# A change to a kernel

A Trainium2 kernel in raw Bass. Each change is traced through the code before it is run; then its result is given, and at the end why.

## The inputs

From the reference program:

~~~python
kernel_name = 'mk_sandwich_d1_jaxref_r8_7fdab2'
_drawn_inputs = setup_inputs
def setup_inputs(seed: int=0):
    np.random.seed(seed)
    _w = jnp.asarray
    def _L0_attn_setup():
        import jax, jax.numpy as jnp
        import numpy as np
        B, T, C, R = (8, 128, 128, 64)
        EPS = 1e-05
        key = jax.random.key(seed)
        ks = jax.random.split(key, 8)
        x = jax.random.normal(ks[0], (B, T, C), dtype=jnp.float32)
        W_attn = jax.random.normal(ks[1], (3 * C, C), dtype=jnp.float32) * 0.02
        W_proj = jax.random.normal(ks[2], (C, C), dtype=jnp.float32) * 0.02
        lora_attn_A = jax.random.normal(ks[3], (C, R), dtype=jnp.float32) * 0.02
        lora_attn_B = jax.random.normal(ks[4], (R, 3 * C), dtype=jnp.float32) * 0.02
        lora_proj_A = jax.random.normal(ks[5], (C, R), dtype=jnp.float32) * 0.02
        lora_proj_B = jax.random.normal(ks[6], (R, C), dtype=jnp.float32) * 0.02
        bn_gamma = jnp.ones((3 * C,), dtype=jnp.float32)
        bn_beta = jnp.zeros((3 * C,), dtype=jnp.float32)
        return {'x': x, 'W_attn': W_attn, 'W_proj': W_proj, 'lora_attn_A': lora_attn_A, 'lora_attn_B': lora_attn_B, 'lora_proj_A': lora_proj_A, 'lora_proj_B': lora_proj_B, 'bn_gamma': bn_gamma, 'bn_beta': bn_beta}
    _L0_attn_in = _L0_attn_setup()
    def _L0_ffn_setup():
        import jax, jax.numpy as jnp
        import numpy as np
        E = 16
        F_C = 2.0
        D = 128
        I = 4 * D
        IS = 2 * D
        B, S = (4, 128)
        key = jax.random.key(seed)
        ks = jax.random.split(key, 8)
        w = 0.02
        return {'hidden_states': jax.random.normal(ks[0], (B, S, D), dtype=jnp.float32), 'gate_w': jax.random.normal(ks[1], (E, D), dtype=jnp.float32) * w, 'Wg': jax.random.normal(ks[2], (E, I, D), dtype=jnp.float32) * w, 'Wu': jax.random.normal(ks[3], (E, I, D), dtype=jnp.float32) * w, 'Wd': jax.random.normal(ks[4], (E, D, I), dtype=jnp.float32) * w, 'Sg': jax.random.normal(ks[5], (IS, D), dtype=jnp.float32) * w, 'Su': jax.random.normal(ks[6], (IS, D), dtype=jnp.float32) * w, 'Sd': jax.random.normal(ks[7], (D, IS), dtype=jnp.float32) * w}
    _L0_ffn_in = _L0_ffn_setup()
    _d = {'L0_attn_x': _L0_attn_in['x'], 'L0_attn_W_attn': _L0_attn_in['W_attn'], 'L0_attn_W_proj': _L0_attn_in['W_proj'], 'L0_attn_lora_attn_A': _L0_attn_in['lora_attn_A'], 'L0_attn_lora_attn_B': _L0_attn_in['lora_attn_B'], 'L0_attn_lora_proj_A': _L0_attn_in['lora_proj_A'], 'L0_attn_lora_proj_B': _L0_attn_in['lora_proj_B'], 'L0_attn_bn_gamma': _L0_attn_in['bn_gamma'], 'L0_attn_bn_beta': _L0_attn_in['bn_beta'], 'L0_ffn_gate_w': _L0_ffn_in['gate_w'], 'L0_ffn_Wg': _L0_ffn_in['Wg'], 'L0_ffn_Wu': _L0_ffn_in['Wu'], 'L0_ffn_Wd': _L0_ffn_in['Wd'], 'L0_ffn_Sg': _L0_ffn_in['Sg'], 'L0_ffn_Su': _L0_ffn_in['Su'], 'L0_ffn_Sd': _L0_ffn_in['Sd']}
    _x0 = _d['L0_attn_x']
    _d['L0_attn_x'] = jax.random.normal(jax.random.fold_in(jax.random.key(seed), 1), (16, 256, 128), dtype=_x0.dtype)
    del _x0
    return _d
def setup_inputs(seed=0):
    import zlib
    import numpy as np
    out = dict(_drawn_inputs(seed))
    spreads = {'L0_attn_bn_gamma': (1.0, 0.2), 'L0_attn_bn_beta': (0.0, 0.1)}
    factors = {}
    for name, (base, spread) in spreads.items():
        noise = np.random.default_rng([zlib.crc32(name.encode()), seed]).standard_normal(out[name].shape)
        drawn = base * np.exp(spread * noise) if base else spread * noise
        out[name] = jnp.asarray(drawn.astype(out[name].dtype))
    for name, factor in factors.items():
        out[name] = (out[name] * factor).astype(out[name].dtype)
    return out
~~~

## The kernel

This version passes the check below. Parts that the changes do not touch are left out, as marked.

~~~python
from contextlib import ExitStack
import concourse.bass as bass
from concourse import mybir
F32 = mybir.dt.float32
BF16 = mybir.dt.bfloat16
F16 = mybir.dt.float16
I32 = mybir.dt.int32
ALU = mybir.AluOpType
ACT = mybir.ActivationFunctionType
AX = mybir.AxisListType.X
P = 128
EPS = 1e-5
MASKED = -1.0e30
ds = bass.ds
def pipeline(eng, body, steps, lo, hi, turn=2):
    for n in range(lo):
        body(n // turn, n % turn)
    with eng.Fori(lo // turn, hi // turn) as h:
        for k in range(turn):
            body(h, k)
    for n in range(hi, steps):
        body(n // turn, n % turn)
def stage(h, k, behind, count, turn=2):
    n = turn * h + k - behind
    if isinstance(n, int) and not 0 <= n < count:
        return None
    return n, h + (k - behind) // turn, (k - behind) % turn
def need(eng, semaphore, value):
    if not isinstance(value, int) or value > 0:
        eng.wait_ge(semaphore, value)
def build(nc, x, low_rank_in, attn_w_in, ffn_w_in, w_experts, out):
    TOK = x.shape[0]
    D = x.shape[1]
    NT = TOK // P
    B = TOK // 256
    R = low_rank_in.shape[0]
    E = w_experts.shape[0]
    CAP = TOK * 2 // E
    NS = CAP // P
    IC = w_experts.shape[2] // (3 * P)
    GU = 2 * IC * P
    SC = (ffn_w_in.shape[1] - E) // (3 * P)
    NG = TOK // 512
    NCH = TOK // P
    ROW = D + E
    DIGITS = 15
    FOUR_BIT = 21
    LEFT = (2 * DIGITS - 2 - FOUR_BIT) // 2 + 1
    UPPER = DIGITS - 8
    SIGNED = 3
    UP64 = 2.0 ** 64
    SCALE = float(D) ** -0.5
    W_UP = 64.0
    XB, OB, AHEAD = 4, 4, 4
    assert D == P and CAP == 512 and E * 8 == P and NCH * E == 512 and NG * 2 == DIGITS + 1
    table = nc.dram_tensor("token_table", [TOK, ROW], F32, kind="Internal").ap()
    SHARES = ((0, 1), (2, 3), (4, 5), (6, 7), (8, 9), (10, 11), (12, 14), (13, 15))
    NPL = len(SHARES)
    planes = [nc.dram_tensor(f"ffn_plane{m}", [TOK, D], F32, kind="Internal").ap() for m in range(NPL)]
    def plane_of(n):
        return [m for m in range(NPL) if n in SHARES[m]][0]
    def opens(n):
        return n == SHARES[plane_of(n)][0]
    def written_before(n):
        share = SHARES[plane_of(n)]
        return share[share.index(n) - 1]
    def closing(m):
        return SHARES[m][-1]
    with ExitStack() as ctx:
        def sb(name, shape, dt=F32):
            return ctx.enter_context(nc.sbuf_tensor(name, shape, dt))
        def sem(name):
            return ctx.enter_context(nc.semaphore(name))
        bank = [ctx.enter_context(nc.psum_tensor(f"bank{i}", [P, 512], F32)) for i in range(8)]
        x_sb = sb("x_sb", [P, NT, D])
        xT = sb("xT", [P, TOK])
# ... lines 77 to 80 left out
        before = sb("before", [P, P], F16)
# ... lines 82 to 150 left out
        sg, su = ffn_w[:, 0:SC * P], ffn_w[:, SC * P:2 * SC * P]
        sd = ffn_w[:, 2 * SC * P:3 * SC * P].rearrange("p (c d) -> p c d", d=D)
# ... lines 153 to 189 left out
        sgelu, sup = early[:, 0:SC, :], early[:, SC:2 * SC, :]
        shid = early[:, 2 * SC:4 * SC, :].rearrange("p (k c) n -> p k c n", k=2)
        hsum = xn[:, :, :, :].rearrange("p g i d -> p (g i d)")[:, 0:TOK].rearrange("p (t d) -> p t d", d=D)
# ... lines 193 to 203 left out
        hid = sb("hid", [P, 2, IC, CAP])
        eo = sb("eo", [P, OB, NS, D])
# ... lines 206 to 265 left out
        sh_gate_done = sem("sh_gate_done")
        sh_up_done = sem("sh_up_done")
        sh_gelu = sem("sh_gelu")
        sh_up = sem("sh_up")
        sh_hid = sem("sh_hid")
        sh_out_done = sem("sh_out_done")
        sh_out_copied = sem("sh_out_copied")
# ... lines 273 to 312 left out
        PER_MAX, PER_IDX = 2, 3
        PLACES = 4
        FIRST, PER = 12, 3
        SOFT = ((0, 3 * NT // 4), (3 * NT // 4, NT))
        SOFT_STEP = B + 3
        A_STEPS, A_LO, A_HI = B + 7, 8, B - 2
        def expert(n):
            return n if 0 <= n < E else None
        x_v = x.rearrange("(t q) d -> q t d", q=P)
        out_v = out.rearrange("(t q) d -> q t d", q=P)
        planes_v = [a.rearrange("(q t) d -> q t d", q=P) for a in planes]
        table_v = table.rearrange("(t q) r -> q t r", q=P)
        zeros = hid[:, 0, 0:2, :].rearrange("p c n -> p (c n)")
        LAST = ((0, 4), (4, 12), (12, 20), (20, 28), (28, 32))
        LAST_LOADS = ((0, 4), (4, 12), (12, 20), (20, 32))
        ON_POOL = (0, 2, 3, 6, 7, 10)
        def normed(g, i, width):
            return xn[:, ds(g, 1), i, 0:width].rearrange("p a d -> p (a d)")
        block = ctx.enter_context(nc.Block())
        @block.sync
        def _(sp):
            for g in range(NG):
                if g >= 4:
                    sp.wait_ge(x_loaded[g % 4], 16 * (g // 4))
                sp.dma_start(x_sb[:, 4 * g:4 * g + 4, :], x_v[:, 4 * g:4 * g + 4, :]).then_inc(x_loaded[g % 4], 16)
            for e in range(2):
# ... lines 339 to 341 left out
            def load_now(n, k):
                need(sp, vals_done, n - 1)
                sp.dma_start(xT_now[:, k, :], xT[:, ds(256 * n, 256)]).then_inc(xT_now_loaded[k], 16)
            def body(h, k):
                if s := stage(h, k, -1, B):
                    load_now(s[0], s[2])
                if s := stage(h, k, 4, B):
                    n, _, kk = s
                    sp.wait_ge(xr_ready, n + 1)
                    sp.dma_start(table_v[:, ds(2 * n, 2), 0:D], xr[:, kk, :, :]).then_inc(xr_stored[kk], 16)
                if s := stage(h, k, 5, B):
                    n, _, kk = s
                    sp.wait_ge(xrT_ready, n + 1)
                    sp.dma_start(xT[:, ds(256 * n, 256)], xrT[:, kk, :]).then_inc(xrT_kept[kk], 16)
            def zero(m, lo, hi):
                rows = planes[m].rearrange("(q r) d -> q (r d)", q=P).rearrange("q (b n) -> q b n", n=1024)
                sp.dma_start(rows[:, lo:hi, :], zeros.unsqueeze(1).to_broadcast([P, hi - lo, 1024])).then_inc(zeroed, 16)
            sp.wait_ge(xT_ready, NG)
            load_now(0, 0)
            pipeline(sp, body, A_STEPS, A_LO, A_HI)
# ... lines 362 to 371 left out
            def load_plane(m):
                n, k = closing(m), m % 2
                sp.wait_ge(scattered[n % OB], 16 * NS * (n // OB + 1))
                need(sp, plane_added, 4 * (m - 1))
                for seg in range(4):
                    t = slice(8 * seg, 8 * seg + 8)
                    sp.dma_start(arrived[k][:, t, :], planes_v[m][:, t, :]).then_inc(plane_loaded[k][seg], 16)
# ... lines 379 to 396 left out
            for g in range(NG):
# ... lines 398 to 400 left out
                sp.dma_start(out_v[:, 4 * g:4 * g + 4, :], x_sb[:, 4 * g:4 * g + 4, :]).then_inc(stored, 16)
            sp.wait_ge(stored, 16 * NG)
        @block.gpsimd
        def _(pool):
            done = [0]
            def step(ins):
                done[0] += 1
                ins.then_inc(consts_step, 1)
                pool.wait_ge(consts_step, done[0])
            def diagonal(tile, value, base, fill_where=ALU.not_equal):
                return nc.gpsimd.affine_select(out=tile, in_=tile, compare_op=fill_where, fill=value, base=base,
                                               pattern=[[-1, tile.shape[-1]]], channel_multiplier=1)
# ... lines 413 to 422 left out
            def first(h, k):
                if s := stage(h, k, 0, NG):
                    g = s[0]
                    pool.wait_ge(ln1_var, g + 1)
                    need(pool, ln1_done_act, 2 * (g - 1))
                    nc.gpsimd.tensor_tensor(rstd[:, k, :], veps[:, k, :], neg_half[:, 0:4],
                                            ALU.pow).then_inc(ln1_rstd, 1)
# ... lines 430 to 461 left out
            def body(h, k):
                if s := stage(h, k, 1, B):
# ... lines 464 to 467 left out
                    for j in range(2):
                        nc.gpsimd.tensor_scalar(eps_psum2[:, kk, j:j + 1], psums[:, kk, j:j + 1], psums[:, kk, j:j + 1], EPS,
                                                ALU.mult, ALU.mult).then_inc(psums_squared, 1)
                if s := stage(h, k, 4, B):
                    n, hh, kk = s
# ... lines 473 to 480 left out
                    nc.gpsimd.tensor_tensor(xr[:, kk, :, :], xr[:, kk, :, :],
                                            rstd2[:, 1 - kk, 2:4].unsqueeze(2).to_broadcast([P, 2, D]),
                                            ALU.mult).then_inc(xr_ready, 1)
                if s := stage(h, k, 2, B + 2):
                    n, _, kk = s
# ... lines 486 to 489 left out
                        pool.sem_inc(pool_waited, 1)
                        nc.gpsimd.tensor_tensor(veps2[:, kk, 0:2], square_sum[:, kk, :], eps_psum2[:, kk, :],
                                                ALU.add).then_inc(f_var, 1)
                        pool.wait_ge(f_var, n + 1)
                    pool.wait_ge(norm_var, n + 1)
                    need(pool, xr_ready, n - 2)
                    nc.gpsimd.tensor_tensor(rstd2[:, kk, :], veps2[:, kk, :], neg_half[:, 0:4],
                                            ALU.pow).then_inc(norm_pow, 1)
            pipeline(pool, body, A_STEPS, A_LO, A_HI)
            with pool.Fori(0, NG // 2) as h:
                for k in range(2):
                    g = 2 * h + k
                    for c in range(SC):
                        pool.wait_ge(sh_gelu, SC * g + c + 1)
                        pool.wait_ge(sh_up, SC * g + c + 1)
                        nc.gpsimd.tensor_tensor(shid[:, k, c, :], sgelu[:, c, :], sup[:, c, :],
                                                ALU.mult).then_inc(sh_hid, 1)
            def gather(n):
                k = n % XB
                pool.wait_ge(idx_step, PER_IDX * (n + 1))
                if n >= XB:
                    pool.wait_ge(xg_turned, n - XB + 1)
                    pool.wait_ge(kept, n - XB + 1)
                pool.sem_inc(pool_waited, 1)
                for t in range(NS):
                    nc.gpsimd.indirect_dma_start(
                        out=xg[:, k, t, :], out_offset=None, in_=table[:, :],
                        in_offset=bass.IndirectOffsetOnAxis(ap=idx[:, n, t:t + 1], axis=0)).then_inc(gathered[k], 16)
            def scatter(n):
# ... lines 519 to 529 left out
                for t in range(NS):
                    if n == E - 1:
                        pool.wait_ge(tail_scaled, t + 1)
                    nc.gpsimd.indirect_dma_start(
                        out=planes[plane_of(n)][:, :],
                        out_offset=bass.IndirectOffsetOnAxis(ap=place[:, n, t:t + 1], axis=0),
                        in_=eo[:, k, t, :], in_offset=None,
                        compute_op=ALU.bypass if opens(n) else ALU.add).then_inc(scattered[k], 16)
            for b in range(2):
                pool.wait_ge(xr_stored[b], 16 * (B // 2))
# ... lines 540 to 546 left out
            def last_shift(n):
                lo, hi = LAST[n]
                pool.wait_ge(fin_var, n + 1)
                nc.gpsimd.tensor_tensor(fin_rstd[:, lo:hi], fin_veps[:, lo:hi], neg_half[:, 0:hi - lo],
                                        ALU.pow).then_inc(fin_pow, 1)
                nc.gpsimd.tensor_scalar(fin_minus[:, lo:hi], fin_mv[:, lo:hi, 0], -1.0, None, ALU.mult).then_inc(fin_pow, 1)
                pool.wait_ge(fin_pow, 2 * n + 2)
                nc.gpsimd.tensor_tensor(fin_less[:, lo:hi], fin_minus[:, lo:hi], fin_rstd[:, lo:hi],
                                        ALU.mult).then_inc(fin_shift, 1)
            def last_adds(n):
                lo, hi = LAST[n]
                for p in range(lo // 2, hi // 2):
                    if p in ON_POOL:
                        pool.wait_ge(fin_normed, 2 * p + 2)
                        t = slice(2 * p, 2 * p + 2)
                        nc.gpsimd.tensor_tensor(x_sb[:, t, :], x_sb[:, t, :], hsum[:, t, :],
                                                ALU.add).then_inc(fin_ready_pool, 1)
# ... lines 564 to 568 left out
        def _(pe):
# ... lines 570 to 628 left out
            nc.tensor.matmul(bank[4][:, 0:1], wns[:, 1, :], bn[:, 7, 0:1], start=True, stop=True).then_inc(fold_pe, 1)
            pe.wait_ge(xT_ready, NG)
            pe.wait_ge(ffn_loaded, 16)
            def body(h, k):
# ... lines 633 to 695 left out
            def turn_queries(n):
                need(pe, z_copied, n)
                need(pe, xrT_ready, n - 6)
                nc.tensor.matmul(bank[0][:, 0:256], mix[:, :], xT[:, ds(256 * n, 256)],
                                 start=True, stop=True).then_inc(z_done, 1)
# ... lines 701 to 704 left out
            for p in range(2):
                pe.wait_ge(soft_dve[p], 5)
            for a in range(4):
                last = nc.tensor.transpose(bank[0][:, a * P:(a + 1) * P],
                                           score[:, 8 * a:8 * a + 8, :].rearrange("p t e -> p (t e)"), ident[:, :])
            last.then_inc(score_turned, 1)
            for b in range(2):
                pe.wait_ge(xrT_kept[b], 16 * (B // 2))
            pe.wait_ge(consts_ready, 2)
            def out_half(g, a):
                if a == 0:
                    pe.wait_ge(sh_hid, SC * (g + 1))
                    need(pe, sh_out_copied, g)
                for j in range(2 * a, 2 * a + 2):
                    for c in range(SC):
                        last = nc.tensor.matmul(bank[5][:, j * D:(j + 1) * D],
                                                shid[:, g % 2, c, j * P:(j + 1) * P], sd[:, c, :],
                                                start=c == 0, stop=c == SC - 1)
                if a == 1:
                    last.then_inc(sh_out_done, 1)
            def sum_counts(i):
                pe.wait_ge(counted, i + 1)
                if i >= SIGNED:
                    pe.wait_ge(counted_act, i - SIGNED + 1)
                nc.tensor.matmul(bank[6][:, 0:7], same_expert[:, :], count[:, :],
                                 start=True, stop=True).then_inc(counts_summed, 1)
            def shared(g):
                for c in range(SC):
                    if SC * g + c == DIGITS:
                        pe.wait_ge(rank_dve, 1)
                        nc.tensor.transpose(bank[0][:, 0:E], least_wide[0:E, :], ident[0:E, 0:E]).then_inc(rank_pe, 1)
                    if g < NG:
                        cols = slice(512 * g, 512 * g + 512)
                        need(pe, sh_gelu, SC * (g - 1) + c + 1)
                        nc.tensor.matmul(bank[1 + c][:, :], sg[:, c * P:(c + 1) * P], xT[:, cols],
                                         start=True, stop=True).then_inc(sh_gate_done, 1)
                        need(pe, sh_up, SC * (g - 1) + c + 1)
                        nc.tensor.matmul(bank[3 + c][:, :], su[:, c * P:(c + 1) * P], xT[:, cols],
                                         start=True, stop=True).then_inc(sh_up_done, 1)
                        if SC * g + c < DIGITS:
                            sum_counts(SC * g + c)
                    if g >= 1:
                        out_half(g - 1, c)
            for g in range(NG):
                shared(g)
            pe.wait_ge(rank_dve, 6)
            for i, a in enumerate((above_sum, equal_sum)):
                nc.tensor.matmul(bank[7][:, i * E:(i + 1) * E], before[:, :], a[:, :, 31], start=True, stop=True)
            nc.tensor.matmul(bank[7][:, 2 * E:3 * E], ones16[:, :], above_sum[:, :, 31],
                             start=True, stop=True).then_inc(rank_pe, 1)
            pe.wait_ge(rank_dve, 11)
            base_wide = chunk_base[:, :].unsqueeze(2).to_broadcast([P, E, 32])
            for i, a in enumerate((above_sum[:, :, :], equal_taken[:, :, :], base_wide)):
                last = nc.tensor.matmul(bank[0][:, :].rearrange("p (e j) -> p e j", j=32), differ[:, :], a,
                                        start=i == 0, stop=i == 2)
            last.then_inc(rank_pe, 1)
            for i, a in enumerate((above_sum[:, :, 31], equal_taken[:, :, 31], chunk_base[:, :])):
                last = nc.tensor.matmul(bank[6][:, 0:E], shift[:, :], a, start=i == 0, stop=i == 2)
            last.then_inc(rank_pe, 1)
            pe.wait_ge(rank_dve, 12)
            pe.wait_ge(rank_act, 1)
            def look_up(n):
                pe.wait_ge(started_ready, n + 1)
                if n >= 1:
                    pe.wait_ge(idx_step, PER_IDX * n)
                for t in range(NS):
                    last = nc.tensor.matmul(bank[0][:, t * 33:t * 33 + 33], started[:, n % 2, t * P:(t + 1) * P],
                                            rank_steps[:, n, :], start=True, stop=True)
                last.then_inc(looked_up, 1)
            def turn_tokens(n):
                k = n % XB
                pe.wait_ge(gathered[k], 16 * NS * (n // XB + 1))
                if n >= 1:
                    pe.wait_ge(xgT_lo_ready, n)
                for t in range(NS):
                    last = nc.tensor.transpose(bank[1][:, t * P:(t + 1) * P], xg[:, k, t, 0:D], ident[:, :])
                last.then_inc(xg_turned, 1)
            def product(dst, k, c):
                cols = slice(c * P, (c + 1) * P)
                nc.tensor.matmul(dst, w_gu_hi[:, k, cols], xgT_hi[:, k, :], start=True, stop=False)
                nc.tensor.matmul(dst, w_gu_hi[:, k, cols], xgT_lo[:, k, :], start=False, stop=False)
                return nc.tensor.matmul(dst, w_gu_lo[:, k, cols], xgT_hi[:, k, :], start=False, stop=True)
            def gate_up(n, c):
                if c == 0:
                    pe.wait_ge(gu_lo_ready, n + 1)
                    pe.wait_ge(gu_hi_ready, n + 1)
                    pe.wait_ge(xgT_hi_ready, n + 1)
                    pe.wait_ge(xgT_lo_ready, n + 1)
                need(pe, gelu_done, IC * n + c - 1)
                product(bank[2 + c % 2][:, :], n % 2, c).then_inc(gate_done, 1)
                need(pe, hid_done, IC * n + c - 1)
                product(bank[4 + c % 2][:, :], n % 2, IC + c).then_inc(up_done, 1)
# ... lines 797 to 802 left out
                for t in range(NS):
                    made = bank[2 + t][:, 0:D] if tail else bank[6 + k][:, t * D:(t + 1) * D]
                    for c in range(IC):
                        last = nc.tensor.matmul(made, hid[:, k, c, t * P:(t + 1) * P],
                                                w_down[:, k, c * P:(c + 1) * P], start=c == 0, stop=c == IC - 1)
                    if tail:
                        last.then_inc(tail_done, 1)
                if not tail:
                    last.then_inc(eo_done, 1)
            for n in range(AHEAD + 1):
                look_up(n)
            shared(NG)
            turn_tokens(0)
            for n in range(E + 1):
                if n < E:
                    gate_up(n, 0)
                if n >= 1:
                    down(n - 1)
                if n < E:
                    gate_up(n, 1)
                if n + 1 < E:
# ... lines 824 to 832 left out
            def sum_before(b):
                if b % 2 == 0:
                    pe.wait_ge(plane_added, 4 * (NPL - 2) + b // 2 + 1)
                nc.tensor.matmul(bank[b][:, :], ident[:, :], hsum[:, 4 * b:4 * b + 4, :], start=True, stop=False)
# ... lines 837 to 844 left out
        def _(act):
# ... lines 846 to 848 left out
            def prepare(part):
                if part == 0:
                    act.wait_ge(prep_pe, 2)
                    nc.scalar.activation(wm_raw[:, :], bank[3][:, 0:384], ACT.Copy).then_inc(prep_act, 1)
                    nc.scalar.activation(wmp[:, :], bank[4][:, 0:D], ACT.Copy).then_inc(prep_act, 1)
                elif part == 1:
                    act.wait_ge(prep_pe, 4)
                    nc.scalar.activation(wmT[:, :].rearrange("p (r k) -> p k r", k=3),
                                         bank[5][:, 0:384].rearrange("p (k r) -> p k r", k=3),
                                         ACT.Copy).then_inc(prep_act, 1)
                    nc.scalar.activation(wmpT[:, :], bank[6][:, 0:P], ACT.Copy).then_inc(prep_act, 1)
                else:
                    act.wait_ge(prep_pe, 6)
                    nc.scalar.activation(wn[:, :, :], bank[3][:, 0:384].rearrange("p (k r) -> p k r", k=3),
                                         ACT.Copy).then_inc(prep_act, 1)
                    nc.scalar.activation(p2T_raw[:, :], bank[4][:, 0:D], ACT.Copy).then_inc(prep_act, 1)
            def first_norm(h, k):
                if s := stage(h, k, 0, NG):
# ... lines 867 to 874 left out
                if s := stage(h, k, 1, NG):
                    g, _, kk = s
                    act.wait_ge(ln1_turned, g + 1)
                    nc.scalar.activation(xT[:, ds(512 * g, 512)], bank[kk][:, :], ACT.Copy).then_inc(xT_ready, 1)
                    if isinstance(g, int) and g < 2:
                        prepare(g + 1)
            pipeline(act, first_norm, NG + 1, 4, NG)
            def body(h, k):
                s0 = stage(h, k, 0, B)
                if s := stage(h, k, 1, B):
                    n, _, kk = s
                    act.wait_ge(probs_turned, n + 1)
                    need(act, f_done, n - 1)
                    nc.scalar.activation(probsT[:, kk, :], bank[3][:, 0:384], ACT.Copy).then_inc(probsT_ready, 1)
                if s := stage(h, k, -1, B):
                    copy_queries(s[0], s[2])
# ... lines 891 to 899 left out
                if s := stage(h, k, 5, B):
# ... lines 901 to 903 left out
                    need(act, xrT_kept[kk], 16 * hh)
                    nc.scalar.activation(xrT[:, kk, :], bank[0][:, 256:512], ACT.Copy).then_inc(xrT_ready, 1)
                if s := stage(h, k, 2, B):
                    n, _, kk = s
# ... lines 908 to 916 left out
            def soft_exponents(p):
                act.wait_ge(soft_dve[p], 2)
                lo, hi = SOFT[p]
                nc.scalar.activation(logit[:, lo:hi, :], logit[:, lo:hi, :], ACT.Exp).then_inc(soft_exp[p], 1)
            def copy_queries(n, k):
                act.wait_ge(z_done, n + 1)
                need(act, scores_done, n - 1)
                nc.scalar.activation(zT[:, k, :], bank[0][:, 0:256], ACT.Identity,
                                     bias=mix_bias[:, 0:1]).then_inc(z_copied, 1)
# ... lines 926 to 929 left out
            act.wait_ge(score_turned, 1)
            nc.scalar.activation(by_expert[:, :], bank[0][:, :], ACT.Copy).then_inc(by_expert_ready, 1)
            def count_signs(i):
                k = i % 2
                act.wait_ge(search_step, FIRST + PER * i)
                nc.scalar.activation(below[:, :], cand[:, k, 3:4].bitcast(F32), ACT.Copy, scale=UP64).then_inc(below_ready, 1)
                act.wait_ge(below_ready, i - SIGNED + 1)
                nc.scalar.activation(signs[:, :], by_expert[:, :], ACT.Sign, bias=below[:, 0:1],
                                     scale=UP64 * (1.0 - 2.0 ** -24), accum_out=count[:, 2:3]).then_inc(counted_act, 1)
            def shared(g):
                if g < NG:
                    for c in range(SC):
                        if SIGNED <= SC * g + c < DIGITS:
                            count_signs(SC * g + c)
                        act.wait_ge(sh_gate_done, SC * g + c + 1)
                        need(act, sh_hid, SC * (g - 1) + c + 1)
                        nc.scalar.activation(sgelu[:, c, :], bank[1 + c][:, :], ACT.Gelu).then_inc(sh_gelu, 1)
                        act.wait_ge(sh_up_done, SC * g + c + 1)
                        nc.scalar.activation(sup[:, c, :], bank[3 + c][:, :], ACT.Copy).then_inc(sh_up, 1)
                if g >= 1:
                    act.wait_ge(sh_out_done, g)
                    nc.scalar.activation(hsum[:, 4 * (g - 1):4 * g, :], bank[5][:, :].rearrange("p (j d) -> p j d", d=D),
                                         ACT.Copy).then_inc(sh_out_copied, 1)
            for g in range(NG):
                shared(g)
            def weights_hi(n):
                k = n % 2
                act.wait_ge(gu_loaded[k], 16 * (n // 2 + 1))
                need(act, up_done, IC * (n - 1))
                nc.scalar.activation(w_gu_hi[:, k, :], w_gu[:, k, :], ACT.Copy, scale=W_UP).then_inc(gu_hi_ready, 1)
            def tokens_hi(n):
                act.wait_ge(xg_turned, n + 1)
                need(act, up_done, IC * (n - 1))
                nc.scalar.activation(xgT_hi[:, n % 2, :], bank[1][:, :], ACT.Copy).then_inc(xgT_hi_ready, 1)
            def gelus(n, c):
                act.wait_ge(gate_done, IC * n + c + 1)
                need(act, hid_done, IC * n + c - 1)
                nc.scalar.activation(gelu[:, c % 2, :], bank[2 + c % 2][:, :], ACT.Gelu,
                                     scale=1.0 / W_UP).then_inc(gelu_done, 1)
            weights_hi(0)
            act.wait_ge(rank_pe, 3)
            nc.scalar.activation(rank_steps[:, :, 0:32], bank[0][:, :].rearrange("p (e j) -> p e j", j=32),
                                 ACT.Copy).then_inc(rank_act, 1)
            shared(NG)
            tokens_hi(0)
            for n in range(E):
                gelus(n, 0)
                if n + 1 < E:
                    weights_hi(n + 1)
                gelus(n, 1)
                if n + 1 < E:
                    tokens_hi(n + 1)
                gelus(n, 2)
                gelus(n, 3)
# ... lines 984 to 989 left out
        def _(dve):
# ... lines 991 to 994 left out
            def stats(h, j, k):
# ... lines 996 to 1007 left out
                dve.wait_ge(ln1_step, 2 + LN1 * (g + 1))
                nc.vector.tensor_scalar(veps[:, k, :], mv[:, k, :, 1], EPS, None, ALU.add).then_inc(ln1_var, 1)
                if before_this:
                    shift_and_norm(g - 1, 1 - k, 1)
            def shift_and_norm(g, k, i):
                if i == 0:
                    dve.wait_ge(ln1_rstd, g + 1)
                    need(dve, ln1_done_act, 2 * (g - 1))
                    nc.vector.scalar_tensor_tensor(out=shiftm[:, k, :], in0=mv[:, k, :, 0], scalar=-1.0,
                                                   in1=rstd[:, k, :], op0=ALU.mult, op1=ALU.mult).then_inc(ln1_shift, 1)
                nc.vector.tensor_scalar(normed(g, i, D), x_sb[:, ds(4 * g + i, 1), :].rearrange("p a d -> p (a d)"),
                                        mv[:, k, i, 0:1], rstd[:, k, i:i + 1], ALU.subtract,
                                        ALU.mult).then_inc(ln1_done, 1)
            for g in range(4):
                stats(0, g, g % 2)
# ... lines 1023 to 1028 left out
            nc.vector.scalar_tensor_tensor(out=p2T[:, :], in0=p2T_mean[:, :].to_broadcast([P, D]), scalar=-1.0 / D,
                                           in1=p2T_raw[:, :], op0=ALU.mult, op1=ALU.add).then_inc(fold_mean, 1)
            for i in range(2):
                shift_and_norm(NG - 1, (NG - 1) % 2, i)
            dve.wait_ge(moments_done, 1)
            nc.vector.tensor_scalar(gram[:, :], bank[2][:, 0:D + 1], 1.0 / TOK, None, ALU.mult).then_inc(fold_dve, 1)
            dve.wait_ge(fold_pe, 1)
            dve.wait_ge(prep_act, 6)
            nc.vector.tensor_tensor(wgram[:, :], bank[3][:, 0:384], wmT[:, :], ALU.mult).then_inc(fold_dve, 1)
            dve.wait_ge(fold_pe, 2)
            nc.vector.tensor_copy(bn[:, 0, :], bank[4][:, 0:3]).then_inc(fold_dve, 1)
            dve.wait_ge(fold_dve, 3)
            nc.vector.tensor_tensor(bn[:, 1, :], bn[:, 0, :], bn[:, 0, :], ALU.mult).then_inc(fold_dve, 1)
            dve.wait_ge(fold_pe, 3)
            dve.wait_ge(fold_dve, 4)
# ... lines 1044 to 1046 left out
            dve.wait_ge(fold_pow, 1)
            nc.vector.tensor_tensor(bn[:, 5, :], bn[:, 4, :], gamma[:, :], ALU.mult).then_inc(fold_dve, 1)
            dve.wait_ge(fold_dve, 7)
            for j in range(2):
                nc.vector.tensor_scalar(wns[:, j, :], wn[:, j, :], bn[:, 5, j:j + 1], None, ALU.mult).then_inc(fold_dve, 1)
            nc.vector.tensor_tensor(bn[:, 6, :], bn[:, 0, :], bn[:, 5, :], ALU.mult).then_inc(fold_dve, 1)
            nc.vector.tensor_scalar(wns[:, 2, :], wn[:, 2, :], bn[:, 5, 2:3], None, ALU.mult).then_inc(fold_dve, 1)
            dve.wait_ge(fold_dve, 10)
            nc.vector.tensor_tensor(bn[:, 7, :], beta[:, :], bn[:, 6, :], ALU.subtract).then_inc(fold_dve, 1)
            dve.wait_ge(fold_dve, 12)
            nc.vector.tensor_copy(bv_wide[:, :], bn[:, 7, 2:3].to_broadcast([P, P])).then_inc(fold_dve, 1)
            dve.wait_ge(fold_pe, 4)
            nc.vector.tensor_scalar(mix[:, :], bank[3][:, 0:D], -SCALE, None, ALU.mult).then_inc(fold_dve, 1)
            dve.wait_ge(fold_pe, 6)
            nc.vector.tensor_scalar(mix_bias[:, :], bank[4][:, 0:1], -SCALE, None, ALU.mult).then_inc(fold_dve, 1)
            nc.vector.tensor_copy(outw[:, 0, :], bank[5][:, 0:D]).then_inc(fold_dve, 1)
            dve.wait_ge(fold_pe, 7)
            nc.vector.tensor_copy(outw[:, 1, :], bank[6][:, 0:D]).then_inc(fold_dve, 1)
            dve.wait_ge(fold_dve, 17)
            def body(h, k):
# ... lines 1067 to 1081 left out
                if s := stage(h, k, 3, B):
                    n, _, kk = s
                    dve.wait_ge(norm_pow, n + 1)
                    for j in range(2):
                        xt = x_sb[:, ds(2 * n + j, 1), :].rearrange("p a d -> p (a d)")
                        nc.vector.scalar_tensor_tensor(out=xt, in0=bank[5 + kk][:, j * D:(j + 1) * D],
                                                       scalar=rstd2[:, kk, j:j + 1],
                                                       in1=xt, op0=ALU.mult, op1=ALU.add).then_inc(x2_ready, 1)
                    for j in range(2):
                        dve.wait_ge(x2_ready, 2 * n + 1 + j)
# ... lines 1092 to 1109 left out
            def soft_less_max(p):
                lo, hi = SOFT[p]
                dve.wait_ge(logits_done, hi // 2)
                lg = bank[(7, 1)[p]][:, 0:(hi - lo) * E].rearrange("p (t e) -> p t e", e=E)
                nc.vector.tensor_reduce(rmax[:, lo:hi], lg, AX, ALU.max).then_inc(soft_dve[p], 1)
                dve.wait_ge(soft_dve[p], 1)
                nc.vector.tensor_tensor(logit[:, lo:hi, :], lg, rmax[:, lo:hi].unsqueeze(2).to_broadcast([P, hi - lo, E]),
                                        ALU.subtract).then_inc(soft_dve[p], 1)
            def soft_divide(p):
                lo, hi = SOFT[p]
                dve.wait_ge(soft_exp[p], 1)
                nc.vector.tensor_reduce(rsum[:, lo:hi], logit[:, lo:hi, :], AX, ALU.add).then_inc(soft_dve[p], 1)
                dve.wait_ge(soft_dve[p], 3)
                nc.vector.reciprocal(rinv[:, lo:hi], rsum[:, lo:hi]).then_inc(soft_dve[p], 1)
                dve.wait_ge(soft_dve[p], 4)
                nc.vector.tensor_tensor(score[:, lo:hi, :], logit[:, lo:hi, :],
                                        rinv[:, lo:hi].unsqueeze(2).to_broadcast([P, hi - lo, E]),
                                        ALU.mult).then_inc(soft_dve[p], 1)
# ... lines 1128 to 1195 left out
                def flat(a):
                    return a[:, :, :].rearrange("p e j -> p (e j)")
# ... lines 1198 to 1218 left out
            def start_slots(n):
                if n >= 2:
                    dve.wait_ge(looked_up, n - 1)
                nc.vector.tensor_scalar(started[:, n % 2, :], slot_row[:, :], first_rank[:, n:n + 1], None,
                                        ALU.is_ge).then_inc(started_ready, 1)
            def index(n):
                dve.wait_ge(looked_up, n + 1)
                lk = bank[0][:, 0:NS * 33].rearrange("p (t j) -> p t j", j=33)
                nc.vector.tensor_tensor(passed[:, :, :], lk[:, :, 0:32], slot_col[:, :, :], ALU.is_le).then_inc(idx_step, 1)
                dve.wait_ge(idx_step, PER_IDX * n + 1)
                nc.vector.tensor_reduce(passed_sum[:, :], passed[:, :, :], AX, ALU.add).then_inc(idx_step, 1)
                dve.wait_ge(idx_step, PER_IDX * n + 2)
                nc.vector.scalar_tensor_tensor(out=idx[:, n, :], in0=lk[:, :, 32], scalar=32.0, in1=passed_sum[:, :],
                                               op0=ALU.mult, op1=ALU.add).then_inc(idx_step, 1)
            def places(b):
                of = slice(PLACES * b, PLACES * (b + 1))
                dve.wait_ge(idx_step, PER_IDX * PLACES * (b + 1))
                nc.vector.tensor_scalar(low_part[:, of, :], idx[:, of, :], P - 1, 5, ALU.bitwise_and,
                                        ALU.logical_shift_left).then_inc(place_step, 1)
                dve.wait_ge(place_step, b + 1)
                nc.vector.scalar_tensor_tensor(out=place[:, of, :], in0=idx[:, of, :], scalar=7, in1=low_part[:, of, :],
                                               op0=ALU.logical_shift_right, op1=ALU.bitwise_or).then_inc(places_ready, 1)
            def add_plane(m, seg):
                t = slice(8 * seg, 8 * seg + 8)
                dve.wait_ge(plane_loaded[m % 2][seg], 16 * (m // 2 + 1))
                if m >= 1:
                    dve.wait_ge(plane_added, 4 * (m - 1) + seg + 1)
                nc.vector.tensor_tensor(hsum[:, t, :], hsum[:, t, :], arrived[m % 2][:, t, :],
                                        ALU.add).then_inc(plane_added, 1)
            def keep_scores(n):
                dve.wait_ge(gathered[n % XB], 16 * NS * (n // XB + 1))
                nc.vector.tensor_scalar(weight[:, n, :].unsqueeze(2), xg[:, n % XB, :, D + n:D + n + 1], 1.0 / W_UP, None,
                                        ALU.mult).then_inc(kept, 1)
            def weights_lo(n):
                k = n % 2
                dve.wait_ge(gu_hi_ready, n + 1)
                need(dve, up_done, IC * (n - 1))
                nc.vector.scalar_tensor_tensor(out=w_gu_lo[:, k, :], in0=w_gu[:, k, :], scalar=W_UP,
                                               in1=w_gu_hi[:, k, :], op0=ALU.mult,
                                               op1=ALU.subtract).then_inc(gu_lo_ready, 1)
            def tokens_lo(n):
                k = n % 2
                dve.wait_ge(xgT_hi_ready, n + 1)
                need(dve, up_done, IC * (n - 1))
                nc.vector.tensor_tensor(xgT_lo[:, k, :], bank[1][:, :], xgT_hi[:, k, :],
                                        ALU.subtract).then_inc(xgT_lo_ready, 1)
# ... lines 1265 to 1279 left out
            def hidden(n, c):
                if c == 0:
                    need(dve, eo_done, n - 1)
                dve.wait_ge(gelu_done, IC * n + c + 1)
                dve.wait_ge(up_done, IC * n + c + 1)
                nc.vector.tensor_tensor(hid[:, n % 2, c, :], gelu[:, c % 2, :], bank[4 + c % 2][:, :],
                                        ALU.mult).then_inc(hid_done, 1)
# ... lines 1287 to 1296 left out
            ADD_AFTER = 6
            ADDS = {}
# ... lines 1299 to 1336 left out
            def last_stats(n):
                lo, hi = LAST[n]
                for i in range(lo, hi):
                    if i % 4 == 0:
                        dve.wait_ge(summed, i // 4 + 1)
                    nc.vector.bn_stats(fin_stat[:, i, :], bank[i // 4][:, i % 4 * D:i % 4 * D + D]).then_inc(fin_step, 1)
            def last_var(n):
                lo, hi = LAST[n]
                dve.wait_ge(fin_step, lo + hi)
                for i in range(lo, hi):
                    nc.vector.bn_aggr(fin_mv[:, i, :], fin_stat[:, i, :]).then_inc(fin_step, 1)
                dve.wait_ge(fin_step, 2 * hi)
                nc.vector.tensor_scalar(fin_veps[:, lo:hi], fin_mv[:, lo:hi, 1], EPS, None, ALU.add).then_inc(fin_var, 1)
            def last_add(n):
                lo, hi = LAST[n]
                for p in range(lo // 2, hi // 2):
                    if p not in ON_POOL:
                        dve.wait_ge(fin_normed, 2 * p + 2)
                        t = slice(2 * p, 2 * p + 2)
                        nc.vector.tensor_tensor(x_sb[:, t, :], x_sb[:, t, :], hsum[:, t, :],
                                                ALU.add).then_inc(fin_ready_dve, 1)
# ... lines 1358 to 1364 left out
def kernel(**inputs):
# ... lines 1366 to 1385 left out
    args = {k: nc.dram_tensor(f"in_{k}", v.shape, mybir.dt.from_np(v.dtype), kind="ExternalInput").ap()
            for k, v in arrays.items()}
    out = nc.dram_tensor("out", (x.shape[0] * x.shape[1], d), F32, kind="ExternalOutput").ap()
# ... lines 1389 to 1392 left out
~~~

## The check

Each version is built for the chip and then run in the instruction-level simulator with its race detector on. The run must end, and the outputs must be finite and agree with the reference within bounds. A version can fail by a data race, a semaphore race, a deadlock, NaN or inf, wrong values, a read of memory that it has not written, or a refusal by the build. The simulator fills memory that was never written with NaN and refuses most reads of bytes that still belong to an earlier tile.

## Change 1, to the kernel above

~~~diff
--- before.py
+++ after.py
@@ -326,6 +326,15 @@
         LAST = ((0, 4), (4, 12), (12, 20), (20, 28), (28, 32))
         LAST_LOADS = ((0, 4), (4, 12), (12, 20), (20, 32))
         ON_POOL = (0, 2, 3, 6, 7, 10)
+        KEPT = 3
+        halves_k = [shid[:, k, :, :] for k in range(2)]
+        halves_hid = [hid[:, 0, 2:4, :], hid[:, 1, 0:2, :], hid[:, 1, 2:4, :]]
+        halves_eo = [eo[:, 2 * k:2 * k + 2, :, :].rearrange("p k t d -> p k (t d)") for k in range(2)]
+        shid_of = (halves_k[0], halves_k[1], halves_hid[0], halves_hid[1], halves_hid[2], halves_eo[0], halves_eo[1],
+                   halves_k[0])
+        OUT_BANK = (5, 7, 5, 1, 2, 3, 4, 5)
+        def quarter_of(step):
+            return ((step - 4) // 4, step % 4) if 4 <= step < 4 + 4 * KEPT else None
         def normed(g, i, width):
             return xn[:, ds(g, 1), i, 0:width].rearrange("p a d -> p (a d)")
         block = ctx.enter_context(nc.Block())
@@ -496,14 +505,12 @@
                     nc.gpsimd.tensor_tensor(rstd2[:, kk, :], veps2[:, kk, :], neg_half[:, 0:4],
                                             ALU.pow).then_inc(norm_pow, 1)
             pipeline(pool, body, A_STEPS, A_LO, A_HI)
-            with pool.Fori(0, NG // 2) as h:
-                for k in range(2):
-                    g = 2 * h + k
-                    for c in range(SC):
-                        pool.wait_ge(sh_gelu, SC * g + c + 1)
-                        pool.wait_ge(sh_up, SC * g + c + 1)
-                        nc.gpsimd.tensor_tensor(shid[:, k, c, :], sgelu[:, c, :], sup[:, c, :],
-                                                ALU.mult).then_inc(sh_hid, 1)
+            for g in range(NG):
+                for c in range(SC):
+                    pool.wait_ge(sh_gelu, SC * g + c + 1)
+                    pool.wait_ge(sh_up, SC * g + c + 1)
+                    nc.gpsimd.tensor_tensor(shid_of[g][:, c, :], sgelu[:, c, :], sup[:, c, :],
+                                            ALU.mult).then_inc(sh_hid, 1)
             def gather(n):
                 k = n % XB
                 pool.wait_ge(idx_step, PER_IDX * (n + 1))
@@ -711,17 +718,19 @@
             for b in range(2):
                 pe.wait_ge(xrT_kept[b], 16 * (B // 2))
             pe.wait_ge(consts_ready, 2)
-            def out_half(g, a):
-                if a == 0:
-                    pe.wait_ge(sh_hid, SC * (g + 1))
-                    need(pe, sh_out_copied, g)
-                for j in range(2 * a, 2 * a + 2):
-                    for c in range(SC):
-                        last = nc.tensor.matmul(bank[5][:, j * D:(j + 1) * D],
-                                                shid[:, g % 2, c, j * P:(j + 1) * P], sd[:, c, :],
-                                                start=c == 0, stop=c == SC - 1)
-                if a == 1:
+            def out_quarter(g, j):
+                pe.wait_ge(sh_hid, SC * (g + 1))
+                if j == 0 and KEPT > g >= 2:
+                    pe.wait_ge(sh_out_copied, g - 1)
+                for c in range(SC):
+                    last = nc.tensor.matmul(bank[OUT_BANK[g]][:, j * D:(j + 1) * D],
+                                            shid_of[g][:, c, j * P:(j + 1) * P], sd[:, c, :],
+                                            start=c == 0, stop=c == SC - 1)
+                if j == 3:
                     last.then_inc(sh_out_done, 1)
+            def out_quarters(g, lo, hi):
+                for j in range(lo, hi):
+                    out_quarter(g, j)
             def sum_counts(i):
                 pe.wait_ge(counted, i + 1)
                 if i >= SIGNED:
@@ -733,25 +742,29 @@
                     if SC * g + c == DIGITS:
                         pe.wait_ge(rank_dve, 1)
                         nc.tensor.transpose(bank[0][:, 0:E], least_wide[0:E, :], ident[0:E, 0:E]).then_inc(rank_pe, 1)
-                    if g < NG:
-                        cols = slice(512 * g, 512 * g + 512)
-                        need(pe, sh_gelu, SC * (g - 1) + c + 1)
-                        nc.tensor.matmul(bank[1 + c][:, :], sg[:, c * P:(c + 1) * P], xT[:, cols],
-                                         start=True, stop=True).then_inc(sh_gate_done, 1)
-                        need(pe, sh_up, SC * (g - 1) + c + 1)
-                        nc.tensor.matmul(bank[3 + c][:, :], su[:, c * P:(c + 1) * P], xT[:, cols],
-                                         start=True, stop=True).then_inc(sh_up_done, 1)
-                        if SC * g + c < DIGITS:
-                            sum_counts(SC * g + c)
-                    if g >= 1:
-                        out_half(g - 1, c)
+                    cols = slice(512 * g, 512 * g + 512)
+                    need(pe, sh_gelu, SC * (g - 1) + c + 1)
+                    nc.tensor.matmul(bank[1 + c][:, :], sg[:, c * P:(c + 1) * P], xT[:, cols],
+                                     start=True, stop=True).then_inc(sh_gate_done, 1)
+                    need(pe, sh_up, SC * (g - 1) + c + 1)
+                    nc.tensor.matmul(bank[3 + c][:, :], su[:, c * P:(c + 1) * P], xT[:, cols],
+                                     start=True, stop=True).then_inc(sh_up_done, 1)
+                    if SC * g + c < DIGITS:
+                        sum_counts(SC * g + c)
+                    if q := quarter_of(SC * g + c):
+                        out_quarter(*q)
             for g in range(NG):
                 shared(g)
+            pe.wait_ge(sh_gelu, SC * NG - 1)
+            out_quarters(3, 0, 4)
             pe.wait_ge(rank_dve, 6)
+            pe.wait_ge(sh_out_copied, 2)
             for i, a in enumerate((above_sum, equal_sum)):
                 nc.tensor.matmul(bank[7][:, i * E:(i + 1) * E], before[:, :], a[:, :, 31], start=True, stop=True)
             nc.tensor.matmul(bank[7][:, 2 * E:3 * E], ones16[:, :], above_sum[:, :, 31],
                              start=True, stop=True).then_inc(rank_pe, 1)
+            pe.wait_ge(sh_gelu, SC * NG)
+            out_quarters(4, 0, 2)
             pe.wait_ge(rank_dve, 11)
             base_wide = chunk_base[:, :].unsqueeze(2).to_broadcast([P, E, 32])
             for i, a in enumerate((above_sum[:, :, :], equal_taken[:, :, :], base_wide)):
@@ -809,9 +822,18 @@
                         last.then_inc(tail_done, 1)
                 if not tail:
                     last.then_inc(eo_done, 1)
-            for n in range(AHEAD + 1):
-                look_up(n)
-            shared(NG)
+            look_up(0)
+            out_quarters(4, 2, 4)
+            look_up(1)
+            pe.wait_ge(sh_up, SC * NG)
+            out_quarters(5, 0, 4)
+            look_up(2)
+            out_quarters(6, 0, 4)
+            look_up(3)
+            pe.wait_ge(sh_out_copied, KEPT)
+            out_quarters(7, 0, 4)
+            look_up(4)
+            pe.wait_ge(sh_out_copied, NG)
             turn_tokens(0)
             for n in range(E + 1):
                 if n < E:
@@ -937,21 +959,24 @@
                 nc.scalar.activation(signs[:, :], by_expert[:, :], ACT.Sign, bias=below[:, 0:1],
                                      scale=UP64 * (1.0 - 2.0 ** -24), accum_out=count[:, 2:3]).then_inc(counted_act, 1)
             def shared(g):
-                if g < NG:
-                    for c in range(SC):
-                        if SIGNED <= SC * g + c < DIGITS:
-                            count_signs(SC * g + c)
-                        act.wait_ge(sh_gate_done, SC * g + c + 1)
-                        need(act, sh_hid, SC * (g - 1) + c + 1)
-                        nc.scalar.activation(sgelu[:, c, :], bank[1 + c][:, :], ACT.Gelu).then_inc(sh_gelu, 1)
-                        act.wait_ge(sh_up_done, SC * g + c + 1)
-                        nc.scalar.activation(sup[:, c, :], bank[3 + c][:, :], ACT.Copy).then_inc(sh_up, 1)
-                if g >= 1:
-                    act.wait_ge(sh_out_done, g)
-                    nc.scalar.activation(hsum[:, 4 * (g - 1):4 * g, :], bank[5][:, :].rearrange("p (j d) -> p j d", d=D),
-                                         ACT.Copy).then_inc(sh_out_copied, 1)
+                for c in range(SC):
+                    if SIGNED <= SC * g + c < DIGITS:
+                        count_signs(SC * g + c)
+                    act.wait_ge(sh_gate_done, SC * g + c + 1)
+                    need(act, sh_hid, SC * (g - 1) + c + 1)
+                    nc.scalar.activation(sgelu[:, c, :], bank[1 + c][:, :], ACT.Gelu).then_inc(sh_gelu, 1)
+                    act.wait_ge(sh_up_done, SC * g + c + 1)
+                    nc.scalar.activation(sup[:, c, :], bank[3 + c][:, :], ACT.Copy).then_inc(sh_up, 1)
+                    if (q := quarter_of(SC * g + c - 1)) and q[1] == 3:
+                        keep_out(q[0])
+            def keep_out(g):
+                act.wait_ge(sh_out_done, g + 1)
+                nc.scalar.activation(hsum[:, 4 * g:4 * g + 4, :],
+                                     bank[OUT_BANK[g]][:, :].rearrange("p (j d) -> p j d", d=D),
+                                     ACT.Copy).then_inc(sh_out_copied, 1)
             for g in range(NG):
                 shared(g)
+            keep_out(KEPT - 1)
             def weights_hi(n):
                 k = n % 2
                 act.wait_ge(gu_loaded[k], 16 * (n // 2 + 1))
@@ -967,10 +992,12 @@
                 nc.scalar.activation(gelu[:, c % 2, :], bank[2 + c % 2][:, :], ACT.Gelu,
                                      scale=1.0 / W_UP).then_inc(gelu_done, 1)
             weights_hi(0)
+            keep_out(KEPT)
             act.wait_ge(rank_pe, 3)
             nc.scalar.activation(rank_steps[:, :, 0:32], bank[0][:, :].rearrange("p (e j) -> p e j", j=32),
                                  ACT.Copy).then_inc(rank_act, 1)
-            shared(NG)
+            for g in range(KEPT + 1, NG):
+                keep_out(g)
             tokens_hi(0)
             for n in range(E):
                 gelus(n, 0)
~~~

### Trace

1. The hunks in order.
- Setup: `KEPT = 3`, `shid_of` (eight views over `shid`, `hid`, `eo`), `OUT_BANK = (5, 7, 5, 1, 2, 3, 4, 5)`, `quarter_of`.
- Pool: the Fori is unrolled and the product is written to `shid_of[g]`; `sh_hid` as before.
- PE: `out_half` becomes `out_quarter`/`out_quarters`, with `sh_out_copied`, `sh_out_done` and new banks.
- PE `shared`: quarters run at steps 4 to 15. Groups 3 and 4 go around the rank matmuls; the rest go between the look-ups, with waits on `sh_gelu`, `sh_up` and `sh_out_copied`.
- ACT: `shared` calls `keep_out`, which copies a bank to `hsum`; more `keep_out` calls follow.

2. Shapes. TOK = 16*256 = 4096, so NG = 8, NT = 32, E = 16, CAP = 512, NS = 4. IS = 256 gives SC = 2; I = 512 gives IC = 4. `shid[:, k, :, :]` is [128, 2, 512]. `hid` is [128, 2, 4, 512], so each half such as `hid[:, 1, 2:4, :]` is [128, 2, 512]. `eo` is [128, 4, 4, 128]; two slots rearranged to `p k (t d)` give [128, 2, 512]. Each view has partition first and `[:, c, :]` is 512 contiguous elements. `hid` and `eo` are F32 by the default of `sb`. SBUF is legal for a Pool output and a stationary operand, and the output quarters are 128 columns inside one bank. Nothing is allocated.

3. `quarter_of` by hand: step 4 gives (0,0), step 7 (0,3), step 8 (1,0), step 12 (2,0), step 15 (2,3); steps 0 to 3 give None. The tuple (0,0) is non-empty, so `if q :=` takes it. Groups 0, 1, 2 are thus complete in the loop; 3 follows it, 4 is split (0,2)/(2,4), then 5, 6, 7. Every quarter appears once and `sh_out_done` rises g = 0..7 in order to 8.

4. Who writes the stationary bytes? `pe.wait_ge(sh_hid, SC * (g + 1))` stands in every quarter: for g = 0 value 2, for g = 7 value 16. Pool raises `sh_hid` once per (g, c) into `shid_of[g]`. Reads after writes close on that line.

5. Can Pool overwrite `halves_k[0]` for g = 7 while group 0 is read? Pool waits for `sh_up` 15. ACT's 15th copy waits for `sh_up_done` 15, which PE gives at step 14. The group 0 quarters were issued at steps 4 to 7, and the Trainium skill (TensorE page) says matmuls start and complete in program order. Closed. `sgelu` and `sup` keep their guard, `need(act, sh_hid, SC * (g - 1) + c + 1)`.

6. `hid` and `eo` as borrowed space. `zeros` is `hid[:, 0, 0:2, :]`; the first borrowed half begins at index 2, so the plane-zeroing DMAs do not meet it. `hidden(0, 2)` writes `hid[:, 0, 2, :]` after `up_done` 3, a PE increment behind every `out_quarters`. `hid[:, 1]` is written later still. `scale_out` is left out; products for `eo` come from `down(0)`, also behind all quarters on PE, whose `eo_done` supplies the order. Whether a left-out line also uses a view of `hid` or `eo` as scratch during the search, or reuses `shid` half 0 before group 7 is read, is not printed.

7. Bank 5. Groups 0, 2, 7. Group 2 starts at step 12 behind `pe.wait_ge(sh_out_copied, g - 1)`, value 1. Group 7 waits for `KEPT` = 3, so group 2 is copied. Bank 7: group 1, steps 8 to 11. The earlier logits in bank 7 were read by `soft_less_max(0)`, and PE waited for `soft_dve[p]` 5. The rank matmuls reuse it behind `sh_out_copied` 2, which is group 1's copy.

8. Banks 1 to 4. The last gelu read of bank 1 is step 14, the 15th `sh_gelu`; the wait is `SC * NG - 1` = 15. Bank 2's last read is the 16th; the wait is 16 before group 4. Banks 3 and 4 are last read by `sh_up` 15 and 16; the wait is 16 before group 5. `turn_tokens(0)` writes bank 1 only after `sh_out_copied` NG = 8, and `gate_up` uses banks 2 to 5 after that. Does PE write a bank while ACT reads it in `keep_out(3)`..`keep_out(7)`? Groups 3 to 7 sit in 1, 2, 3, 4, 5, all distinct, while look-ups use bank 0. No conflict.

9. Accumulation bits. The PSUM page of the Trainium skill says a first matmul clears the bits, not data, over the whole bank on the quadrants it writes. Each quarter finishes both c before the next quarter in that bank starts, so no open group is cut. Group 4's two parts are separated by work in banks 0 and 6 only. Finished columns keep their data.

10. ACT in order: step 8 calls `keep_out(0)` (quarter_of(7) = (0,3)) waiting `sh_out_done` 1, given at PE step 7. Step 12 calls `keep_out(1)`, waiting 2, given at step 11. `keep_out(2)` follows the loop, waiting 3, given at step 15. PE step 12 waits for copy 1, which needs ACT step 8 and so PE step 8 only. No cycle; `count_signs` at step 8 needs counts from earlier PE steps.

11. After the loop, PE needs `sh_gelu` 15, then 16, from ACT steps 14 and 15, before any post-loop ACT wait. `keep_out(3)` needs `sh_out_done` 4, issued before `rank_dve` 6. PE waits for copies 1 and 2 at bank 7, both within ACT's loop. ACT then waits for `rank_pe` 3; PE reaches it through `rank_dve` 11. `rank_act` 1 follows, then `look_up(0)`. `keep_out(4)` waits for 5, supplied after `look_up(0)`; 6, 7 and 8 follow. PE's wait for `KEPT` is met by `keep_out(2)`, already issued earlier. The look-ups still wait only for DVE, and DVE's printed `index` waits for `looked_up`. No cycle among the printed lines.

12. Semaphores: `sh_hid` has Pool alone, `sh_out_done` PE alone, `sh_out_copied` ACT alone, each a queue in order. The final totals 16, 8, 8 are unchanged, so left-out waits on the totals hold. A left-out wait on a middle value cannot be judged.

13. Values: `keep_out(g)` writes `hsum[:, 4g:4g+4]` from `OUT_BANK[g]`, where `out_quarter(g, j)` placed tokens j*128 onward: the same mapping as before. `keep_out` is defined before its first call.

14. Forecast: no printed line breaks. The riskiest new access is Pool's product in `hid` and `eo`, closed at the reading end by PE order into `up_done` and `eo_done`; the remaining risk is an unprinted use of those bytes. A pass is expected.

Verdict before the run: it passes the check (chance of passing: 82 in 100).

### Result

The version passed the check.

## Why change 1 passed

A near version deadlocked:

~~~text
DeadlockException: Deadlock detected!
simulate(): machine quiescent with 7 timeline(s) still parked — deadlock:
  The program has branches, so an instruction said to be still to come may never run.
  Core 0: ACT is stuck at I-3853 (EventSemaphore, just before kernel.py:967): sh_gate_done (Sem168) is 16 and must be >= 17. Everything found on this core that adds to it has run; PE I-2111 (Matmult, kernel.py:747) is the last in program order.
[cut]
~~~

From that version to this one:

~~~diff
--- before.py
+++ after.py
@@ -997,5 +997,4 @@
             nc.scalar.activation(rank_steps[:, :, 0:32], bank[0][:, :].rearrange("p (e j) -> p e j", j=32),
                                  ACT.Copy).then_inc(rank_act, 1)
-            shared(NG)
             for g in range(KEPT + 1, NG):
                 keep_out(g)
~~~

The change drops the `if g < NG:` guard from `shared` on PE and on ACT, so a call `shared(NG)` no longer means "only the last output". The ACT queue could most easily have broken here. The line that keeps it right is the deletion of ACT's `shared(NG)` between the `rank_steps` copy and the `keep_out` loop.

The near version keeps that call. With g = 8 and c = 0, `act.wait_ge(sh_gate_done, SC * g + c + 1)` asks for 17. PE increments `sh_gate_done` only in its own `shared`, called for g = 0 to 7 with two chunks each, which makes 16. The message reports exactly this: "is 16 and must be >= 17", with every increment found already run. ACT then never reaches `keep_out(4)`, so PE's `pe.wait_ge(sh_out_copied, KEPT)` is met but `pe.wait_ge(sh_out_copied, NG)` is not, as traced from the code.

In the version before the change, both engines called `shared(NG)`, and the guard kept both from the gate and up part. The rule comes from the code and the message: a wait must not exceed the total of its increments. In the passing version `keep_out(4)` to `keep_out(7)` wait for `sh_out_done` 5 to 8, and PE supplies 8.

The trace in hindsight. The forecast was right. Steps 10 and 11 decided it: they ran ACT's queue as loop, `keep_out(2)`, `keep_out(3)`, `rank_pe` 3, then `keep_out(4)` to `keep_out(7)`, and found a supplier for each wait. 

There is one gap. Neither step 1 nor step 11 mentions that `shared(NG)` is deleted on ACT and PE, nor counts `sh_gate_done` to 16, the total the near version overruns.

Steps 6 and 12 left open an unprinted use of the borrowed bytes and unprinted waits on middle values. The simulator pass settles both for the checker. On a chip they are not run.

To carry over. When a guard such as `if g < NG:` is removed from a helper, find every call with the out-of-range argument on every engine, and compare the highest wait it would make with the semaphore's total of increments.
